# Rescheduling the first tile's write-back of split weight groups from the SBUF ring to the DRAM scratch

A Trainium2 kernel in raw Bass, reviewed for correctness before it was run.

## The reference

~~~python
import numpy as np
import jax
import jax.numpy as jnp
def _softmax(x, axis=-1):
    return jax.nn.softmax(x, axis=axis)
def _gelu(x):
    return jax.nn.gelu(x, approximate=True)
def _silu(x):
    return jax.nn.silu(x)
def _sigmoid(x):
    return jax.nn.sigmoid(x)
def _layernorm(x, axis=-1, eps=1e-05):
    m = jnp.mean(x, axis=axis, keepdims=True)
    v = jnp.var(x, axis=axis, keepdims=True)
    return (x - m) / jnp.sqrt(v + eps)
def _scatter_add(tgt, idx, src, axis=0):
    return tgt.at[idx].add(src)
def _segment_sum(src, seg, n):
    return jax.ops.segment_sum(src, seg, n)
kernel_name = 'mk_dlrm_tower_d1_rec_r8_fc21fe'
def setup_inputs(seed: int=0):
    np.random.seed(seed)
    _w = jnp.asarray
    def _rec_inputs():
        import jax
        import jax.numpy as jnp
        _tk = jax.random.key(seed)
        dense_ctx = jax.random.normal(jax.random.fold_in(_tk, 190), (2048, 16), jnp.float32)
        ids = jnp.stack([jax.random.randint(jax.random.fold_in(_tk, 200 + f), (2048,), 0, v, jnp.int32) for f, v in enumerate([1250, 1250, 1250, 1250, 125000, 125000, 125000, 1250, 1250, 1250, 12500, 1250, 12500, 1000, 1000, 1000, 12500, 1250, 1250, 1250, 12500, 12500, 1250, 1000, 1000, 1250, 1000, 1250, 12500, 1000, 1000, 1000])], axis=1)
        tbl_0 = 0.05 * jax.random.normal(jax.random.fold_in(_tk, 500 + 0), (1250, 64), jnp.float32)
        tbl_1 = 0.05 * jax.random.normal(jax.random.fold_in(_tk, 500 + 1), (1250, 64), jnp.float32)
        tbl_2 = 0.05 * jax.random.normal(jax.random.fold_in(_tk, 500 + 2), (1250, 64), jnp.float32)
        tbl_3 = 0.05 * jax.random.normal(jax.random.fold_in(_tk, 500 + 3), (1250, 64), jnp.float32)
        tbl_4 = 0.05 * jax.random.normal(jax.random.fold_in(_tk, 500 + 4), (125000, 64), jnp.float32)
        tbl_5 = 0.05 * jax.random.normal(jax.random.fold_in(_tk, 500 + 5), (125000, 64), jnp.float32)
        tbl_6 = 0.05 * jax.random.normal(jax.random.fold_in(_tk, 500 + 6), (125000, 64), jnp.float32)
        tbl_7 = 0.05 * jax.random.normal(jax.random.fold_in(_tk, 500 + 7), (1250, 64), jnp.float32)
        tbl_8 = 0.05 * jax.random.normal(jax.random.fold_in(_tk, 500 + 8), (1250, 64), jnp.float32)
        tbl_9 = 0.05 * jax.random.normal(jax.random.fold_in(_tk, 500 + 9), (1250, 64), jnp.float32)
        tbl_10 = 0.05 * jax.random.normal(jax.random.fold_in(_tk, 500 + 10), (12500, 64), jnp.float32)
        tbl_11 = 0.05 * jax.random.normal(jax.random.fold_in(_tk, 500 + 11), (1250, 64), jnp.float32)
        tbl_12 = 0.05 * jax.random.normal(jax.random.fold_in(_tk, 500 + 12), (12500, 64), jnp.float32)
        tbl_13 = 0.05 * jax.random.normal(jax.random.fold_in(_tk, 500 + 13), (1000, 64), jnp.float32)
        tbl_14 = 0.05 * jax.random.normal(jax.random.fold_in(_tk, 500 + 14), (1000, 64), jnp.float32)
        tbl_15 = 0.05 * jax.random.normal(jax.random.fold_in(_tk, 500 + 15), (1000, 64), jnp.float32)
        tbl_16 = 0.05 * jax.random.normal(jax.random.fold_in(_tk, 500 + 16), (12500, 64), jnp.float32)
        tbl_17 = 0.05 * jax.random.normal(jax.random.fold_in(_tk, 500 + 17), (1250, 64), jnp.float32)
        tbl_18 = 0.05 * jax.random.normal(jax.random.fold_in(_tk, 500 + 18), (1250, 64), jnp.float32)
        tbl_19 = 0.05 * jax.random.normal(jax.random.fold_in(_tk, 500 + 19), (1250, 64), jnp.float32)
        tbl_20 = 0.05 * jax.random.normal(jax.random.fold_in(_tk, 500 + 20), (12500, 64), jnp.float32)
        tbl_21 = 0.05 * jax.random.normal(jax.random.fold_in(_tk, 500 + 21), (12500, 64), jnp.float32)
        tbl_22 = 0.05 * jax.random.normal(jax.random.fold_in(_tk, 500 + 22), (1250, 64), jnp.float32)
        tbl_23 = 0.05 * jax.random.normal(jax.random.fold_in(_tk, 500 + 23), (1000, 64), jnp.float32)
        tbl_24 = 0.05 * jax.random.normal(jax.random.fold_in(_tk, 500 + 24), (1000, 64), jnp.float32)
        tbl_25 = 0.05 * jax.random.normal(jax.random.fold_in(_tk, 500 + 25), (1250, 64), jnp.float32)
        tbl_26 = 0.05 * jax.random.normal(jax.random.fold_in(_tk, 500 + 26), (1000, 64), jnp.float32)
        tbl_27 = 0.05 * jax.random.normal(jax.random.fold_in(_tk, 500 + 27), (1250, 64), jnp.float32)
        tbl_28 = 0.05 * jax.random.normal(jax.random.fold_in(_tk, 500 + 28), (12500, 64), jnp.float32)
        tbl_29 = 0.05 * jax.random.normal(jax.random.fold_in(_tk, 500 + 29), (1000, 64), jnp.float32)
        tbl_30 = 0.05 * jax.random.normal(jax.random.fold_in(_tk, 500 + 30), (1000, 64), jnp.float32)
        tbl_31 = 0.05 * jax.random.normal(jax.random.fold_in(_tk, 500 + 31), (1000, 64), jnp.float32)
        _rk = jax.random.fold_in(_tk, 7)
        W_top1 = 0.0441942 * jax.random.normal(jax.random.fold_in(_tk, 801), (512, 512), jnp.float32)
        W_top2 = 0.0441942 * jax.random.normal(jax.random.fold_in(_tk, 802), (512, 256), jnp.float32)
        W_top3 = 0.0625 * jax.random.normal(jax.random.fold_in(_tk, 803), (256, 1), jnp.float32)
        b_top1 = jnp.zeros((512,), jnp.float32)
        b_top2 = jnp.zeros((256,), jnp.float32)
        return (dense_ctx, ids, tbl_0, tbl_1, tbl_2, tbl_3, tbl_4, tbl_5, tbl_6, tbl_7, tbl_8, tbl_9, tbl_10, tbl_11, tbl_12, tbl_13, tbl_14, tbl_15, tbl_16, tbl_17, tbl_18, tbl_19, tbl_20, tbl_21, tbl_22, tbl_23, tbl_24, tbl_25, tbl_26, tbl_27, tbl_28, tbl_29, tbl_30, tbl_31, W_top1, b_top1, W_top2, b_top2, W_top3)
    dense_ctx, ids, tbl_0, tbl_1, tbl_2, tbl_3, tbl_4, tbl_5, tbl_6, tbl_7, tbl_8, tbl_9, tbl_10, tbl_11, tbl_12, tbl_13, tbl_14, tbl_15, tbl_16, tbl_17, tbl_18, tbl_19, tbl_20, tbl_21, tbl_22, tbl_23, tbl_24, tbl_25, tbl_26, tbl_27, tbl_28, tbl_29, tbl_30, tbl_31, W_top1, b_top1, W_top2, b_top2, W_top3 = _rec_inputs()
    def _L0_rec_setup():
        import jax, jax.numpy as jnp
        import numpy as np
        FIELDS = 32
        EMBED = 64
        BATCH = 1024
        PAIR = FIELDS * (FIELDS - 1) // 2
        def _pair_ids(fields):
            pairs = np.array([(i, j) for i in range(fields - 1) for j in range(i + 1, fields)], dtype=np.int32)
            return (jnp.asarray(pairs[:, 0]), jnp.asarray(pairs[:, 1]))
        key = jax.random.key(seed)
        k1, k2 = jax.random.split(key)
        inputs = jax.random.normal(k1, (BATCH, FIELDS, EMBED), dtype=jnp.float32)
        w = 0.05 * jax.random.normal(k2, (PAIR, EMBED, EMBED), dtype=jnp.float32)
        return {'inputs': inputs, 'w': w}
    _L0_rec_all = _L0_rec_setup()
    _L0_rec_in = {k: v for k, v in _L0_rec_all.items() if k in ('w',)}
    del _L0_rec_all
    return {'dense_ctx': dense_ctx, 'ids': ids, 'tbl_0': tbl_0, 'tbl_1': tbl_1, 'tbl_2': tbl_2, 'tbl_3': tbl_3, 'tbl_4': tbl_4, 'tbl_5': tbl_5, 'tbl_6': tbl_6, 'tbl_7': tbl_7, 'tbl_8': tbl_8, 'tbl_9': tbl_9, 'tbl_10': tbl_10, 'tbl_11': tbl_11, 'tbl_12': tbl_12, 'tbl_13': tbl_13, 'tbl_14': tbl_14, 'tbl_15': tbl_15, 'tbl_16': tbl_16, 'tbl_17': tbl_17, 'tbl_18': tbl_18, 'tbl_19': tbl_19, 'tbl_20': tbl_20, 'tbl_21': tbl_21, 'tbl_22': tbl_22, 'tbl_23': tbl_23, 'tbl_24': tbl_24, 'tbl_25': tbl_25, 'tbl_26': tbl_26, 'tbl_27': tbl_27, 'tbl_28': tbl_28, 'tbl_29': tbl_29, 'tbl_30': tbl_30, 'tbl_31': tbl_31, 'W_top1': W_top1, 'b_top1': b_top1, 'W_top2': W_top2, 'b_top2': b_top2, 'W_top3': W_top3, 'L0_rec_w': _L0_rec_in['w']}
def reference(dense_ctx, ids, tbl_0, tbl_1, tbl_2, tbl_3, tbl_4, tbl_5, tbl_6, tbl_7, tbl_8, tbl_9, tbl_10, tbl_11, tbl_12, tbl_13, tbl_14, tbl_15, tbl_16, tbl_17, tbl_18, tbl_19, tbl_20, tbl_21, tbl_22, tbl_23, tbl_24, tbl_25, tbl_26, tbl_27, tbl_28, tbl_29, tbl_30, tbl_31, W_top1, b_top1, W_top2, b_top2, W_top3, L0_rec_w):
    import jax
    import jax.numpy as jnp
    def _L0_rec_ref(inputs, w):
        import jax, jax.numpy as jnp
        import numpy as np
        FIELDS = 32
        EMBED = 64
        BATCH = 1024
        PAIR = FIELDS * (FIELDS - 1) // 2
        def _pair_ids(fields):
            pairs = np.array([(i, j) for i in range(fields - 1) for j in range(i + 1, fields)], dtype=np.int32)
            return (jnp.asarray(pairs[:, 0]), jnp.asarray(pairs[:, 1]))
        ids_x, ids_y = _pair_ids(FIELDS)
        p = inputs[:, ids_x, :]
        q = inputs[:, ids_y, :]
        pw = jnp.einsum('bpi,pij->bpj', p, w)
        out = jnp.einsum('bpj,bpj->bp', pw, q)
        return out
    e = jnp.stack([tbl_0[ids[:, 0]], tbl_1[ids[:, 1]], tbl_2[ids[:, 2]], tbl_3[ids[:, 3]], tbl_4[ids[:, 4]], tbl_5[ids[:, 5]], tbl_6[ids[:, 6]], tbl_7[ids[:, 7]], tbl_8[ids[:, 8]], tbl_9[ids[:, 9]], tbl_10[ids[:, 10]], tbl_11[ids[:, 11]], tbl_12[ids[:, 12]], tbl_13[ids[:, 13]], tbl_14[ids[:, 14]], tbl_15[ids[:, 15]], tbl_16[ids[:, 16]], tbl_17[ids[:, 17]], tbl_18[ids[:, 18]], tbl_19[ids[:, 19]], tbl_20[ids[:, 20]], tbl_21[ids[:, 21]], tbl_22[ids[:, 22]], tbl_23[ids[:, 23]], tbl_24[ids[:, 24]], tbl_25[ids[:, 25]], tbl_26[ids[:, 26]], tbl_27[ids[:, 27]], tbl_28[ids[:, 28]], tbl_29[ids[:, 29]], tbl_30[ids[:, 30]], tbl_31[ids[:, 31]]], axis=1)
    z = _L0_rec_ref(e, L0_rec_w)
    z = z.reshape(z.shape[0], -1)
    h = jnp.concatenate([z, dense_ctx], axis=1)
    h = jnp.maximum(h @ W_top1 + b_top1, 0.0)
    h = jnp.maximum(h @ W_top2 + b_top2, 0.0)
    y = h @ W_top3
    return y
_drawn_inputs = setup_inputs
def setup_inputs(seed=0):
    import zlib
    import numpy as np
    out = dict(_drawn_inputs(seed))
    spreads = {'b_top1': (0.0, 0.1), 'b_top2': (0.0, 0.1)}
    factors = {'tbl_0': 6.428,
     'tbl_1': 5.987,
     'tbl_2': 5.677,
     'tbl_3': 5.661,
     'tbl_4': 4.81,
     'tbl_5': 6.151,
     'tbl_6': 5.598,
     'tbl_7': 4.816,
     'tbl_8': 5.653,
     'tbl_9': 5.574,
     'tbl_10': 5.534,
     'tbl_11': 5.337,
     'tbl_12': 5.454,
     'tbl_13': 5.104,
     'tbl_14': 5.908,
     'tbl_15': 5.651,
     'tbl_16': 5.072,
     'tbl_17': 5.806,
     'tbl_18': 5.055,
     'tbl_19': 5.652,
     'tbl_20': 5.228,
     'tbl_21': 5.394,
     'tbl_22': 5.702,
     'tbl_23': 5.869,
     'tbl_24': 5.743,
     'tbl_25': 5.311,
     'tbl_26': 5.656,
     'tbl_27': 5.656,
     'tbl_28': 5.833,
     'tbl_29': 5.615,
     'tbl_30': 5.514,
     'tbl_31': 6.085}
    for name, (base, spread) in spreads.items():
        noise = np.random.default_rng([zlib.crc32(name.encode()), seed]).standard_normal(out[name].shape)
        drawn = base * np.exp(spread * noise) if base else spread * noise
        out[name] = jnp.asarray(drawn.astype(out[name].dtype))
    for name, factor in factors.items():
        out[name] = (out[name] * factor).astype(out[name].dtype)
    return out
~~~

## The kernel before

This version passed the check below.

~~~python
from contextlib import ExitStack
import concourse.bass as bass
import numpy as np
from concourse import mybir
FIELDS, EMBED, BATCH, DENSE = 32, 64, 2048, 16
H1, H2 = 512, 256
P = 128
TB = 512
TILES = BATCH // TB
BLOCKS = TB // P
TWINS = FIELDS // 2
def pair_row(i, j):
    return i * (2 * FIELDS - i - 1) // 2 + j - i - 1
def chunk_order():
    chunks = []
    for i in range(FIELDS - 2, -1, -1):
        chunks += [("twin", i, m) for m in range(i // 2 + 1, TWINS)]
        if i % 4 == 0:
            chunks.append(("odd", i, i // 4))
    return chunks
CHUNKS = chunk_order()
STEP = 4
STEPS = len(CHUNKS) // STEP
UNITS = len(CHUNKS) // 2
SLOTS = 32 // 2
ZBANKS = 4
TWIN_CHUNKS = [c for c in CHUNKS if c[0] == "twin"]
ODD = FIELDS // 4
LAG = 2
WG = 8
WGROUPS = len(TWIN_CHUNKS) // WG
WCOLS = WG * P
MLP = H1 // P + H2 // P + 1
def chunk_pairs(chunk):
    kind, i, m = chunk
    if kind == "twin":
        return [(i, 2 * m), (i, 2 * m + 1)]
    return [(4 * m, 4 * m + 1), (4 * m + 2, 4 * m + 3)]
def z_row(c, half):
    bank, step, group = c // (STEP * SLOTS), c % (STEP * SLOTS) // STEP, c % STEP
    return bank * P + 32 * group + 2 * step + half
def dense_row(d):
    return (ZBANKS - 1) * P + 32 * (d // 4) + 28 + d % 4
GATHER_RING, MOV_RING, W_RING, RAW_RING, PROD_RING = 8, 6, 8, 3, 6
W_AHEAD = 3
def tile_schedule(first):
    group_end = {}
    seen = 0
    for c, chunk in enumerate(CHUNKS):
        if chunk[0] == "twin":
            seen += 1
            if seen % WG == 0:
                group_end[seen // WG - 1] = c // STEP
    def arrives(k):
        return 3.12 * (k + 1) + 2.8
    if first:
        ev = [("W", 0), ("W", 1), ("T", 0), ("W", 2), ("W", 3), ("W", 4), ("T", 1), ("W", 5), ("W", 6), ("T", 2)]
    else:
        ev = [("W", 0), ("W", 1), ("W", 2), ("T", 0), ("R",), ("Z", ZBANKS - 1), ("T", 1), ("M", 0), ("T", 2),
              ("M", 1)]
    next_t, next_m, next_w, clock = 3, 2, 7 if first else W_AHEAD, arrives(2) + 2
    for t in range(STEPS):
        lowest = min(i for _, i, _ in CHUNKS[STEP * t:STEP * t + STEP])
        needed = (FIELDS - 1 - lowest) // 2
        while next_t < TWINS and (
                next_t <= needed or first and clock >= arrives(next_t) and next_t <= needed + 1
                or not first and lowest <= (35 if next_t <= 6 else 33) - 2 * next_t):
            if next_t == needed:
                clock = max(clock, arrives(next_t) + 2)
            ev.append(("T", next_t))
            next_t += 1
        ev.append(("S", t))
        clock += 1
        while next_w < WGROUPS and (next_w - W_AHEAD < 0 or group_end[next_w - W_AHEAD] <= t if not first else
                                    next_w < W_RING or group_end[next_w - W_RING] <= t - 1):
            ev.append(("W", next_w))
            next_w += 1
        if next_m < MLP:
            ev.append(("M", next_m))
            next_m += 1
        if t == MLP:
            ev.append(("D",))
        if t >= SLOTS and (t - LAG) % SLOTS == SLOTS - 1:
            ev.append(("Z", t // SLOTS - 1))
    return ev
CHUNK_OF_ODD = {m: c for c, (kind, _, m) in enumerate(CHUNKS) if kind == "odd"}
TWIN_INDEX = {c: n for n, c in enumerate(c for c, x in enumerate(CHUNKS) if x[0] == "twin")}
def last_unit_of_source(i):
    mine = [c for c, (kind, a, m) in enumerate(CHUNKS) if a == i or (kind == "odd" and i == 4 * m + 2)]
    return max(mine) // 2
def last_unit_of_group(g):
    return max(c for c, n in TWIN_INDEX.items() if n // WG == g) // 2
def mov_slot(i):
    return (FIELDS - 2 - i) % MOV_RING
def mov_uses(i):
    slot = mov_slot(i)
    per = len(range(slot, FIELDS - 1, MOV_RING))
    return per, (FIELDS - 2 - i) // MOV_RING + 1
def w_uses(g):
    return len(range(g % W_RING, WGROUPS, W_RING)), g // W_RING + 1
def tower_kernel(nc, ids, tables, dense, w_twin, w_odd, w1, b1, w2, b2, w3, out):
    fp32, f32r, i32 = mybir.dt.float32, mybir.dt.float32r, mybir.dt.int32
    ALU, ACT = mybir.AluOpType, mybir.ActivationFunctionType
    w_split = nc.dram_tensor("w_split", (WGROUPS, P, WCOLS), fp32, kind="Internal").ap()
    with ExitStack() as ctx:
        def sb(name, shape, dt=fp32):
            return ctx.enter_context(nc.sbuf_tensor(name, shape, dt))
        def ps(name, shape):
            return ctx.enter_context(nc.psum_tensor(name, shape, fp32))
        def sem(name):
            return ctx.enter_context(nc.semaphore(name))
        ids_sb = sb("ids_sb", [P, BLOCKS * FIELDS], i32)
        rows = sb("rows", [P, GATHER_RING, BLOCKS, P])
        vT = sb("vT", [P, TWINS, TB])
        v_odd = sb("v_odd", [P, 2, TB])
        halves = sb("halves", [P, 2, 2, TB], f32r)
        mov = sb("mov", [P, MOV_RING, 2, TB], f32r)
        w_raw = sb("w_raw", [EMBED, RAW_RING, WCOLS])
        w_ring = sb("w_ring", [P, W_RING, WCOLS], f32r)
        w_odd_raw = sb("w_odd_raw", [P, ODD, 2, EMBED])
        w_odd_sb = sb("w_odd_sb", [P, ODD, 3, EMBED], f32r)
        prod = sb("prod", [P, PROD_RING, 2, TB])
        sel = sb("sel", [P, SLOTS, 32])
        ident = sb("ident", [P, P])
        z_sb = sb("z_sb", [P, ZBANKS, TB])
        h1_sb = sb("h1_sb", [P, H1 // P, TB])
        h2_sb = sb("h2_sb", [P, H2 // P, TB])
        y_sb = sb("y_sb", [1, TB])
        w1_sb = sb("w1_sb", [P, ZBANKS, H1])
        w2_sb = sb("w2_sb", [P, H1 // P, H2])
        w3_sb = sb("w3_sb", [P, H2 // P])
        b1_sb = sb("b1_sb", [P, H1 // P])
        b2_sb = sb("b2_sb", [P, H2 // P])
        proj = [ps(f"proj{n}", [P, 2, TB]) for n in range(2)]
        z_ps = [ps(f"z_ps{n}", [P, TB]) for n in range(2)]
        turn_ps = ps("turn_ps", [P, TB])
        mlp_ps = ps("mlp_ps", [P, TB])
        s_passed = sem("waits_passed")
        s_ids = sem("ids_loaded")
        s_rows = [sem(f"rows_gathered{n}") for n in range(GATHER_RING)]
        s_ident = sem("ident_made")
        s_sel = sem("sel_made")
        s_par = sem("parameters_loaded")
        s_oraw = sem("w_odd_loaded")
        s_ohi = sem("w_odd_hi")
        s_olo = sem("w_odd_split")
        s_raw = [sem(f"w_raw_loaded{n}") for n in range(RAW_RING)]
        s_whi = sem("w_hi")
        s_wsp = sem("w_split_done")
        s_scr = [sem(f"w_stored{n}") for n in range(W_RING)]
        s_w = [sem(f"w_loaded{n}") for n in range(W_RING)]
        s_turn = sem("turned")
        s_vt = sem("vt_written")
        s_hi = sem("e_hi")
        s_lo = sem("e_lo")
        s_mov = [sem(f"mov_loaded{n}") for n in range(MOV_RING)]
        s_vodd = [sem(f"v_odd_loaded{n}") for n in range(2)]
        s_proj = sem("projected")
        s_prod = sem("multiplied")
        s_red = sem("reduced")
        s_z = sem("z_copied")
        s_dense = sem("dense_loaded")
        s_tower = sem("tower_summed")
        s_act = sem("tower_activated")
        s_out = sem("out_stored")
        block = ctx.enter_context(nc.Block())
        def wait(eng, s, tile, per_tile, count):
            value = tile * per_tile + count
            if not isinstance(tile, int) or value > 0:
                eng.wait_ge(s, value)
            if not isinstance(tile, int) and eng in alone:
                eng.sem_inc(s_passed, 1)
        alone = []
        def over_tiles(eng, body):
            body(0)
            with eng.Fori(1, TILES) as tile:
                body(tile)
        @block.gpsimd
        def _(pool):
            alone.append(pool)
            pool.memset(ident[:, :], 0.0).then_inc(s_ident, 1)
            pool.wait_ge(s_ident, 1)
            pool.affine_select(out=ident[:, :], in_=ident[:, :], compare_op=ALU.not_equal, fill=1.0,
                               base=0, pattern=[[-1, P]], channel_multiplier=1).then_inc(s_ident, 1)
            def body(tile):
                for n in range(GATHER_RING):
                    wait(pool, s_rows[n], tile, 2 * 128, 0)
                pool.dma_start(ids_sb[:, :], ids[tile, :, :]).then_inc(s_ids, 16)
                wait(pool, s_ids, tile, 16, 16)
                for k in range(TWINS):
                    wait(pool, s_turn, tile, TWINS, k - GATHER_RING + 1)
                    for blk in range(BLOCKS):
                        for half in range(2):
                            field = 2 * (TWINS - 1 - k) + half
                            at = blk * FIELDS + field
                            pool.indirect_dma_start(
                                rows[:, k % GATHER_RING, blk, half * EMBED:(half + 1) * EMBED], None,
                                tables[field],
                                bass.IndirectOffsetOnAxis(ap=ids_sb[:, at:at + 1], axis=0),
                            ).then_inc(s_rows[k % GATHER_RING], 16)
            over_tiles(pool, body)
        @block.sync
        def _(sp):
            alone.append(sp)
            def load_raw(g):
                if g >= RAW_RING:
                    sp.wait_ge(s_wsp, g - RAW_RING + 1)
                sp.dma_start(w_raw[:, g % RAW_RING, :], w_twin[g, :, :]).then_inc(s_raw[g % RAW_RING], 16)
            def store_split(g):
                sp.wait_ge(s_wsp, g + 1)
                sp.dma_start(w_split[g, :, :], w_ring[:, g % W_RING, :].bitcast(fp32)).then_inc(s_scr[g % W_RING], 16)
            def weights(tile, g):
                if isinstance(tile, int):
                    for n in (range(RAW_RING) if g == 0 else [g + RAW_RING - 1]):
                        if n < WGROUPS:
                            load_raw(n)
                    if g:
                        store_split(g - 1)
                    return
                before = g - W_RING if g >= W_RING else max(range(g % W_RING, WGROUPS, W_RING))
                wait(sp, s_proj, tile, UNITS, last_unit_of_group(before) + 1 - (UNITS if g < W_RING else 0))
                sp.wait_ge(s_scr[g % W_RING], 16 * w_uses(g)[1])
                sp.dma_start(w_ring[:, g % W_RING, :].bitcast(fp32), w_split[g, :, :]).then_inc(s_w[g % W_RING], 16)
            def sources(tile, k):
                m = TWINS - 1 - k
                wait(sp, s_lo, tile, TWINS, k + 1)
                for i in (2 * m + 1, 2 * m):
                    if i == FIELDS - 1:
                        continue
                    before = i + MOV_RING
                    if before <= FIELDS - 2:
                        wait(sp, s_proj, tile, UNITS, last_unit_of_source(before) + 1)
                    else:
                        before = min(x for x in range(FIELDS - 1) if mov_slot(x) == mov_slot(i))
                        wait(sp, s_proj, tile, UNITS, last_unit_of_source(before) + 1 - UNITS)
                    src = halves[(i % 2) * EMBED:(i % 2 + 1) * EMBED, k % 2, :, :].bitcast(fp32)
                    for half in range(2):
                        sp.dma_start(mov[half * EMBED:(half + 1) * EMBED, mov_slot(i), :, :].bitcast(fp32),
                                     src).then_inc(s_mov[mov_slot(i)], 16)
                if m % 2 == 0:
                    g = m // 2
                    wait(sp, s_vt, tile, TWINS, k + 1)
                    if g + 2 < ODD:
                        wait(sp, s_prod, tile, UNITS, CHUNK_OF_ODD[g + 2] // 2 + 1)
                    else:
                        wait(sp, s_prod, tile, UNITS, CHUNK_OF_ODD[g % 2] // 2 + 1 - UNITS)
                    for half in range(2):
                        sp.dma_start(v_odd[half * EMBED:(half + 1) * EMBED, g % 2, :],
                                     vT[EMBED:P, m + half, :]).then_inc(s_vodd[g % 2], 16)
            def dense_rows(tile):
                wait(sp, s_tower, tile, MLP, H1 // P - MLP)
                for q in range(4):
                    sp.dma_start(z_sb[32 * q + 28:32 * q + 32, ZBANKS - 1, :],
                                 dense[tile, 4 * q:4 * q + 4, :]).then_inc(s_dense, 16)
            def result(tile):
                wait(sp, s_act, tile, MLP, 1)
                sp.dma_start(out[tile - 1, :, :], y_sb[:, :]).then_inc(s_out, 16)
            def body(tile):
                first = isinstance(tile, int)
                for ev in tile_schedule(first):
                    if ev[0] == "W":
                        weights(tile, ev[1])
                    elif ev[0] == "T":
                        sources(tile, ev[1])
                    elif ev[0] == "D":
                        dense_rows(tile)
                    elif ev == ("M", MLP - 1) and not first:
                        result(tile)
                if first:
                    store_split(WGROUPS - 1)
            over_tiles(sp, body)
            result(TILES)
            sp.wait_ge(s_out, 16 * TILES + 16)
        @block.scalar
        def _(act):
            for half in range(2):
                act.dma_start(w_odd_raw[half * EMBED:(half + 1) * EMBED, :, :, :], w_odd).then_inc(s_oraw, 16)
            act.sem_inc(s_act, 1)
            act.sem_inc(s_out, 16)
            act.wait_ge(s_oraw, 32)
            act.wait_ge(s_ohi, 1)
            act.activation(w_odd_sb[:, :, 0:3:2, :], w_odd_raw[:, :, :, :], ACT.Copy).then_inc(s_ohi, 1)
            def load_parameters():
                act.dma_start(w1_sb[:, :, :], w1).then_inc(s_par, 16)
                act.dma_start(w2_sb[:, :, :], w2).then_inc(s_par, 16)
                act.dma_start(w3_sb[:, :], w3).then_inc(s_par, 16)
                act.dma_start(b1_sb[:, :], b1).then_inc(s_par, 16)
                act.dma_start(b2_sb[:, :], b2).then_inc(s_par, 16)
            def weights_hi(g):
                act.wait_ge(s_raw[g % RAW_RING], 16 * (g // RAW_RING + 1))
                if g >= W_RING:
                    act.wait_ge(s_proj, last_unit_of_group(g - W_RING) + 1)
                    act.wait_ge(s_scr[g % W_RING], 16 * (g // W_RING))
                act.activation(w_ring[0:EMBED, g % W_RING, :], w_raw[:, g % RAW_RING, :], ACT.Copy).then_inc(s_whi, 1)
            def turned(tile, k):
                m = TWINS - 1 - k
                wait(act, s_turn, tile, TWINS, k + 1)
                if k == 0:
                    wait(act, s_prod, tile, UNITS, 0)
                act.activation(vT[:, m, :], turn_ps[:, :], ACT.Copy).then_inc(s_vt, 1)
                before = m + 2 if k >= 2 else 1 - k
                for i in (2 * before, 2 * before + 1):
                    if i < FIELDS - 1:
                        per, use = mov_uses(i)
                        wait(act, s_mov[mov_slot(i)], tile, 32 * per, 32 * (use if k >= 2 else use - per))
                act.activation(halves[:, k % 2, 0, :], turn_ps[:, :], ACT.Copy).then_inc(s_hi, 1)
            def tower(tile, n, banks):
                mlp_ps = banks[n % len(banks)]
                wait(act, s_tower, tile, MLP, n + 1 - MLP)
                if n < H1 // P:
                    act.activation(h1_sb[:, n, :], mlp_ps[:, :], ACT.Relu,
                                   bias=b1_sb[:, n:n + 1]).then_inc(s_act, 1)
                elif n < MLP - 1:
                    c = n - H1 // P
                    act.activation(h2_sb[:, c, :], mlp_ps[:, :], ACT.Relu,
                                   bias=b2_sb[:, c:c + 1]).then_inc(s_act, 1)
                else:
                    wait(act, s_out, tile, 16, 0)
                    act.activation(y_sb[:, :], mlp_ps[0:1, :], ACT.Copy).then_inc(s_act, 1)
            def z_copy(tile, G):
                wait(act, s_red, tile, STEPS, SLOTS * (G + 1) if G < ZBANKS - 1 else 0)
                if G < ZBANKS - 1:
                    act.activation(z_sb[:, G, :], z_ps[G % 2][:, :], ACT.Copy).then_inc(s_z, 1)
                    return
                for q in range(4):
                    part = slice(32 * q, 32 * q + 28)
                    last = act.activation(z_sb[part, G, :], z_ps[G % 2][part, :], ACT.Copy)
                last.then_inc(s_z, 1)
            def body(tile):
                first = isinstance(tile, int)
                for ev in tile_schedule(first):
                    if ev[0] == "W" and first:
                        weights_hi(ev[1])
                    elif ev[0] == "T":
                        turned(tile, ev[1])
                        if first and ev[1] == TWINS - 1:
                            load_parameters()
                    elif ev[0] == "M" and not first:
                        tower(tile, ev[1], [mlp_ps])
                    elif ev[0] == "Z" and not (first and ev[1] == ZBANKS - 1):
                        z_copy(tile, ev[1])
                if first:
                    act.wait_ge(s_par, 80)
            over_tiles(act, body)
            z_copy(TILES, ZBANKS - 1)
            for n in range(MLP):
                tower(TILES, n, [mlp_ps, turn_ps])
        @block.vector
        def _(dve):
            dve.memset(w_odd_sb[:, :, :, :].bitcast(fp32), 0.0).then_inc(s_ohi, 1)
            dve.memset(sel[:, :, :], 0.0).then_inc(s_sel, 1)
            dve.wait_ge(s_sel, 1)
            flat = sel[:, :, :].rearrange("p s c -> p (s c)")
            for half in range(2):
                last = 34 * (SLOTS - 1) + half
                dve.memset(flat[half * EMBED:(half + 1) * EMBED, half:last + 1:34], 1.0).then_inc(s_sel, 1)
            dve.wait_ge(s_ohi, 2)
            dve.tensor_tensor(w_odd_sb[EMBED:P, :, 0:3:2, :], w_odd_raw[EMBED:P, :, :, :],
                              w_odd_sb[EMBED:P, :, 0:3:2, :].bitcast(fp32), ALU.subtract).then_inc(s_olo, 1)
            def weights_lo(g):
                dve.wait_ge(s_whi, g + 1)
                dve.tensor_tensor(w_ring[EMBED:P, g % W_RING, :], w_raw[:, g % RAW_RING, :],
                                  w_ring[0:EMBED, g % W_RING, :].bitcast(fp32), ALU.subtract).then_inc(s_wsp, 1)
            def lo(tile, k):
                wait(dve, s_vt, tile, TWINS, k + 1)
                wait(dve, s_hi, tile, TWINS, k + 1)
                dve.tensor_tensor(halves[:, k % 2, 1, :], vT[:, TWINS - 1 - k, :],
                                  halves[:, k % 2, 0, :].bitcast(fp32), ALU.subtract).then_inc(s_lo, 1)
            def multiply(tile, u):
                a, b = CHUNKS[2 * u], CHUNKS[2 * u + 1]
                wait(dve, s_proj, tile, UNITS, u + 1)
                before = u - PROD_RING if u >= PROD_RING else max(range(u, UNITS, PROD_RING)) - UNITS
                wait(dve, s_red, tile, STEPS, before // 2 + 1)
                if a[0] == b[0] == "twin" and a[2] < b[2]:
                    dve.tensor_tensor(prod[:, u % PROD_RING, :, :], proj[u % 2][:, :, :],
                                      vT[:, a[2]:b[2] + 1:b[2] - a[2], :], ALU.mult).then_inc(s_prod, 1)
                    return
                for n, (kind, _, m) in enumerate((a, b)):
                    if kind == "odd":
                        wait(dve, s_vodd[m % 2], tile, 32 * ODD // 2, 32 * ((ODD - 1 - m) // 2 + 1))
                    target = vT[:, m, :] if kind == "twin" else v_odd[:, m % 2, :]
                    last = dve.tensor_tensor(prod[:, u % PROD_RING, n, :], proj[u % 2][:, n, :], target, ALU.mult)
                last.then_inc(s_prod, 1)
            def body(tile):
                first = isinstance(tile, int)
                for ev in tile_schedule(first):
                    if ev[0] == "W" and first:
                        weights_lo(ev[1])
                    elif ev[0] == "T":
                        lo(tile, ev[1])
                    elif ev[0] == "S":
                        multiply(tile, 2 * ev[1])
                        multiply(tile, 2 * ev[1] + 1)
            over_tiles(dve, body)
        @block.tensor
        def _(pe):
            pe.wait_ge(s_ident, 2)
            pe.wait_ge(s_sel, 3)
            pe.wait_ge(s_olo, 1)
            def turn(tile, k):
                wait(pe, s_rows[k % GATHER_RING], tile, 2 * 128, 128 * (k // GATHER_RING + 1))
                wait(pe, s_hi, tile, TWINS, k)
                for blk in range(BLOCKS):
                    last = pe.transpose(turn_ps[:, blk * P:(blk + 1) * P],
                                        rows[:, k % GATHER_RING, blk, :], ident[:, :])
                last.then_inc(s_turn, 1)
            def weights_ready(tile, g):
                if isinstance(tile, int):
                    pe.wait_ge(s_wsp, g + 1)
                else:
                    per, use = w_uses(g)
                    wait(pe, s_w[g % W_RING], tile, 16 * per, 16 * (use - per))
            def source_ready(tile, i):
                per, use = mov_uses(i)
                wait(pe, s_mov[mov_slot(i)], tile, 32 * per, 32 * use)
            def project(tile, u):
                wait(pe, s_prod, tile, UNITS, u - 1)
                for n in range(2):
                    c = 2 * u + n
                    kind, i, m = CHUNKS[c]
                    if kind == "twin":
                        w = TWIN_INDEX[c]
                        if w % WG == 0:
                            weights_ready(tile, w // WG)
                        if m == i // 2 + 1:
                            source_ready(tile, i)
                        wt = w_ring[:, (w // WG) % W_RING, (w % WG) * P:(w % WG + 1) * P]
                        parts = [(wt, i)]
                    else:
                        if m == ODD - 1:
                            source_ready(tile, i + 2)
                        wo = w_odd_sb[:, m, :, :].rearrange("p a l -> p (a l)")
                        parts = [(wo[:, 0:P], i), (wo[:, EMBED:EMBED + P], i + 2)]
                    passes = [(wt, src, part) for wt, src in parts for part in range(2)]
                    for x, (wt, src, part) in enumerate(passes):
                        last = pe.matmul(proj[u % 2][:, n, :], lhsT=wt, rhs=mov[:, mov_slot(src), part, :],
                                         start=(x == 0), stop=(x == len(passes) - 1))
                last.then_inc(s_proj, 1)
            def reduce(tile, t, ago=0):
                bank, slot = t // SLOTS, t % SLOTS
                wait(pe, s_prod, tile, UNITS, 2 * t + 2 - ago * UNITS)
                if slot == 0:
                    wait(pe, s_z, tile, ZBANKS, bank - 1)
                for q in range(STEP):
                    last = pe.matmul(z_ps[bank % 2][32 * q:32 * q + 32, :], lhsT=sel[:, slot, :],
                                     rhs=prod[:, (2 * t + q // 2) % PROD_RING, q % 2, :],
                                     start=(slot == 0), stop=(slot == SLOTS - 1 or t == STEPS - 1))
                last.then_inc(s_red, 1)
            def last_reductions(tile):
                for t in range(STEPS - LAG, STEPS):
                    reduce(tile, t, ago=1)
            def tower(tile, n, banks):
                mlp_ps = banks[n % len(banks)]
                if len(banks) > 1 and n == H1 // P + H2 // P:
                    wait(pe, s_act, tile, MLP, n + 1 - MLP)
                wait(pe, s_act, tile, MLP, n + 2 - len(banks) - MLP)
                if n == 0:
                    pe.wait_ge(s_par, 80)
                    wait(pe, s_z, tile, ZBANKS, -1)
                if n < H1 // P:
                    for G in range(ZBANKS):
                        if n == 0 and G == ZBANKS - 1:
                            wait(pe, s_z, tile, ZBANKS, 0)
                            wait(pe, s_dense, tile, 64, 0)
                        last = pe.matmul(mlp_ps[:, :], lhsT=w1_sb[:, G, n * P:(n + 1) * P], rhs=z_sb[:, G, :],
                                         start=(G == 0), stop=(G == ZBANKS - 1))
                elif n < MLP - 1:
                    c = n - H1 // P
                    for G in range(H1 // P):
                        if len(banks) > 1 and c == 0:
                            wait(pe, s_act, tile, MLP, G + 2 - MLP)
                        last = pe.matmul(mlp_ps[:, :], lhsT=w2_sb[:, G, c * P:(c + 1) * P], rhs=h1_sb[:, G, :],
                                         start=(G == 0), stop=(G == H1 // P - 1))
                else:
                    for G in range(H2 // P):
                        last = pe.matmul(mlp_ps[0:1, :], lhsT=w3_sb[:, G:G + 1], rhs=h2_sb[:, G, :],
                                         start=(G == 0), stop=(G == H2 // P - 1))
                last.then_inc(s_tower, 1)
            def body(tile):
                first = isinstance(tile, int)
                for ev in tile_schedule(first):
                    if ev[0] == "T":
                        turn(tile, ev[1])
                    elif ev[0] == "M" and not first:
                        tower(tile, ev[1], [mlp_ps])
                    elif ev[0] == "S":
                        project(tile, 2 * ev[1])
                        if ev[1] >= LAG:
                            reduce(tile, ev[1] - LAG)
                        project(tile, 2 * ev[1] + 1)
                    elif ev[0] == "R" and not first:
                        last_reductions(tile)
            over_tiles(pe, body)
            last_reductions(TILES)
            for n in range(MLP):
                tower(TILES, n, [mlp_ps, turn_ps])
def kernel(**inputs):
    import concourse.bacc as bacc
    from concourse.bass_utils import run_bass_kernel_spmd
    a = {k: np.asarray(v) for k, v in inputs.items()}
    twin_rows = np.array([[pair_row(*p) for p in chunk_pairs(c)] for c in TWIN_CHUNKS])
    odd_rows = np.array([[pair_row(*p) for p in chunk_pairs(CHUNKS[CHUNK_OF_ODD[g]])] for g in range(ODD)])
    z_rows = np.zeros(ZBANKS * P, np.int64)
    for c, chunk in enumerate(CHUNKS):
        for half, p in enumerate(chunk_pairs(chunk)):
            z_rows[z_row(c, half)] = pair_row(*p)
    for d in range(DENSE):
        z_rows[dense_row(d)] = FIELDS * (FIELDS - 1) // 2 + d
    w = a["L0_rec_w"]
    arrays = {
        "ids": a["ids"].reshape(TILES, BLOCKS, P, FIELDS).transpose(0, 2, 1, 3).reshape(TILES, P, BLOCKS * FIELDS),
        "dense": a["dense_ctx"].reshape(TILES, TB, DENSE).transpose(0, 2, 1),
        "w_twin": w[twin_rows].reshape(WGROUPS, WG, 2, EMBED, EMBED).transpose(0, 3, 1, 2, 4)
                  .reshape(WGROUPS, EMBED, WCOLS),
        "w_odd": w[odd_rows].transpose(2, 0, 1, 3),
        "w1": a["W_top1"][z_rows].reshape(ZBANKS, P, H1).transpose(1, 0, 2),
        "b1": a["b_top1"].reshape(H1 // P, P).T,
        "w2": a["W_top2"].reshape(H1 // P, P, H2).transpose(1, 0, 2),
        "b2": a["b_top2"].reshape(H2 // P, P).T,
        "w3": a["W_top3"].reshape(H2 // P, P).T,
    }
    arrays |= {f"tbl_{f}": a[f"tbl_{f}"] for f in range(FIELDS)}
    arrays = {k: np.ascontiguousarray(v) for k, v in arrays.items()}
    nc = bacc.Bacc("TRN2", target_bir_lowering=False, num_devices=1)
    ap = {k: nc.dram_tensor(k, v.shape, mybir.dt.from_np(v.dtype), kind="ExternalInput").ap()
          for k, v in arrays.items()}
    out = nc.dram_tensor("out", (TILES, 1, TB), mybir.dt.float32, kind="ExternalOutput").ap()
    tower_kernel(nc, ap["ids"], [ap[f"tbl_{f}"] for f in range(FIELDS)], ap["dense"], ap["w_twin"], ap["w_odd"],
                 ap["w1"], ap["b1"], ap["w2"], ap["b2"], ap["w3"], out)
    r = run_bass_kernel_spmd(nc, [arrays], core_ids=[0])
    return r.results[0]["out"].reshape(BATCH, 1)
~~~

## The change

During the first batch tile the hi/lo-split weight groups must be saved to `w_split` so that later tiles can reload them. The change takes these stores out of the weight-loading event and gives them an event of their own, `K`. From step `KEEP_FROM` on, one store is issued per step, and any left over are issued at the end of the tile. The early steps, which wait for gathered rows and raw weights, then no longer share the DMA engines with the write-back traffic.

~~~diff
--- before.py
+++ after.py
@@ -41,8 +41,9 @@
     return bank * P + 32 * group + 2 * step + half
 def dense_row(d):
     return (ZBANKS - 1) * P + 32 * (d // 4) + 28 + d % 4
 GATHER_RING, MOV_RING, W_RING, RAW_RING, PROD_RING = 8, 6, 8, 3, 6
+KEEP_FROM = 8
 W_AHEAD = 3
 def tile_schedule(first):
     group_end = {}
     seen = 0
@@ -57,9 +58,9 @@
         ev = [("W", 0), ("W", 1), ("T", 0), ("W", 2), ("W", 3), ("W", 4), ("T", 1), ("W", 5), ("W", 6), ("T", 2)]
     else:
         ev = [("W", 0), ("W", 1), ("W", 2), ("T", 0), ("R",), ("Z", ZBANKS - 1), ("T", 1), ("M", 0), ("T", 2),
               ("M", 1)]
-    next_t, next_m, next_w, clock = 3, 2, 7 if first else W_AHEAD, arrives(2) + 2
+    next_t, next_m, next_w, next_k, clock = 3, 2, 7 if first else W_AHEAD, 0, arrives(2) + 2
     for t in range(STEPS):
         lowest = min(i for _, i, _ in CHUNKS[STEP * t:STEP * t + STEP])
         needed = (FIELDS - 1 - lowest) // 2
         while next_t < TWINS and (
@@ -74,15 +75,20 @@
         while next_w < WGROUPS and (next_w - W_AHEAD < 0 or group_end[next_w - W_AHEAD] <= t if not first else
                                     next_w < W_RING or group_end[next_w - W_RING] <= t - 1):
             ev.append(("W", next_w))
             next_w += 1
+        if first and t >= KEEP_FROM and next_k < next_w:
+            ev.append(("K", next_k))
+            next_k += 1
         if next_m < MLP:
             ev.append(("M", next_m))
             next_m += 1
         if t == MLP:
             ev.append(("D",))
         if t >= SLOTS and (t - LAG) % SLOTS == SLOTS - 1:
             ev.append(("Z", t // SLOTS - 1))
+    if first:
+        ev += [("K", g) for g in range(next_k, WGROUPS)]
     return ev
 CHUNK_OF_ODD = {m: c for c, (kind, _, m) in enumerate(CHUNKS) if kind == "odd"}
 TWIN_INDEX = {c: n for n, c in enumerate(c for c, x in enumerate(CHUNKS) if x[0] == "twin")}
 def last_unit_of_source(i):
@@ -213,10 +219,8 @@
                 if isinstance(tile, int):
                     for n in (range(RAW_RING) if g == 0 else [g + RAW_RING - 1]):
                         if n < WGROUPS:
                             load_raw(n)
-                    if g:
-                        store_split(g - 1)
                     return
                 before = g - W_RING if g >= W_RING else max(range(g % W_RING, WGROUPS, W_RING))
                 wait(sp, s_proj, tile, UNITS, last_unit_of_group(before) + 1 - (UNITS if g < W_RING else 0))
                 sp.wait_ge(s_scr[g % W_RING], 16 * w_uses(g)[1])
@@ -263,12 +267,12 @@
                     elif ev[0] == "T":
                         sources(tile, ev[1])
                     elif ev[0] == "D":
                         dense_rows(tile)
+                    elif ev[0] == "K":
+                        store_split(ev[1])
                     elif ev == ("M", MLP - 1) and not first:
                         result(tile)
-                if first:
-                    store_split(WGROUPS - 1)
             over_tiles(sp, body)
             result(TILES)
             sp.wait_ge(s_out, 16 * TILES + 16)
         @block.scalar
~~~

## The check

The check is the build for the chip, then a run in the instruction-level simulator with its race detector on. The run must end, and the outputs must be finite and agree with the reference within bounds. The ways it can end:

A. it passes
B. a data race: two accesses to the same memory (SBUF, PSUM or DRAM) that nothing orders, a PSUM bank conflict among them
C. a semaphore race: a wait that different increments can meet, or an increment or clear that is not ordered with a wait and can change what the wait sees
D. deadlock or hang: instructions wait on each other for ever, whether the build finds the cycle, the simulator stops, or the run times out
E. NaN or inf turns up in an output or on the way
F. wrong values: finite, but they differ from the reference by more than the check allows
G. a read of memory that was never written or still holds another tile's data, or an access out of bounds
H. the build refuses the kernel: no space, an operand or instruction that the hardware rules do not allow, or a check of the builder such as low-precision accumulation
I. the chip stops the program with an error

## The review, before the run

**What moved.** `store_split(g)` used to run on the SP queue inside `W g+1`. It now runs at event `K g`, emitted under `if first and t >= KEEP_FROM and next_k < next_w`. So `K 0` appears at t = 8, `K 1` at t = 9, and so on. Only SP acts on `K`; the other engines skip it.

**Who depends on the store.** The store's completion increments `s_scr[g % W_RING]`. In the first tile ACT reads that semaphore before it reuses a ring slot. In `weights_hi(g)`, for `g >= W_RING`, the line is `act.wait_ge(s_scr[g % W_RING], 16 * (g // W_RING))`. So `W 8` on ACT needs the store of group 0, `W 9` that of group 1, and so on. The data ordering is sound: no slot is overwritten before its store has read it. What remains is whether SP can reach the store.

**When `W 8` is emitted.** The first-tile rule is `next_w < W_RING or group_end[next_w - W_RING] <= t - 1`.
- The chunk list starts (29,15), (28,15), odd 7, two chunks of 27, two of 26, three of 25, three of 24, odd 6, four of 23.
- The eighth twin is chunk 8, so `group_end[0] = 2` and `W 8` comes at t = 3.
- The sixteenth twin is chunk 17, so `group_end[1] = 4` and `W 9` comes at t = 5.
- The twenty-fourth is chunk 25, so `W 10` comes at t = 7.
- `K 0` comes only at t = 8, after all three.

**Tracing the engines.**
- ACT passes T 0 to T 4 and arrives at `W 8`. The `s_proj` wait needs 5, which step 2 supplies. It then waits for `s_scr[0] >= 16`, which only `store_split(0)` can raise.
- DVE finishes S 3 and enters `weights_lo(8)`, where it waits for `s_whi >= 9`. ACT has supplied 8.
- SP passes `W 8`, because `load_raw(10)` needs `s_wsp >= 8`. The next SP event is T 5. By the `arrives` clock T 5 is not early at t = 4 (21.4 against 21.52), and at t = 5 it is needed, because `lowest` is 21. `sources` waits for `s_lo >= 6`, but `lo(5)` sits behind DVE's blocked `weights_lo(8)`.
- If T 5 were not there, `W 9` would stop SP anyway: `load_raw(11)` does `sp.wait_ge(s_wsp, 9)`, which is the split of group 8.
- PE runs through project(9) and turn(5), then stops in project(10) on `s_prod >= 9`; DVE has given 8. Pool stops once `s_turn` ceases to advance.

The cycle is SP (T 5) → DVE (`weights_lo(8)`) → ACT (`weights_hi(8)`) → `store_split(0)`, which is later in SP's own stream. No timing can break it. Before the change `store_split(0)` was issued at `W 1`, far ahead.

**Checked and found safe.**
- Store counts: `K` emits groups 0 to 29 once each. Slots 0–5 would receive four increments of 16 and slots 6–7 three, which agrees with `w_uses` in later tiles.
- `store_split` still waits for `s_wsp >= g + 1`, so it never reads an unsplit slot.
- `K g` always follows `W g`, by `next_k < next_w`.
- Later tiles never emit `K`, and their reload waits are unchanged. A reload waits for its own group's store but not explicitly for the last first-tile store from that slot; the passing version had the same property on the same queue.
- Raw ring, `mov`, `halves`, `vT`, `v_odd`, PSUM banks, shapes and numerics are untouched.
- Up to the stall the program performs the accesses of the passing version less the stores to `w_split`, which the first tile does not read, and at `W g` `load_raw(g + 2)` still makes the wait `s_wsp >= g` that the store made, so no new race or bad read comes first.

**Least trusted place.** `KEEP_FROM = 8` against the ring reuse that starts at t = 3. `K 0` would have to precede the first SP event that needs group 8's split.

Chances: A 2%, B 1%, C 1%, D 94%, E 0.3%, F 0.4%, G 0.6%, H 0.5%, I 0.2%.

Forecast: D

## The result

The version deadlocked.

~~~text
DeadlockException: Deadlock detected!
simulate(): machine quiescent with 32 timeline(s) still parked — deadlock:
  core 0 I-1732: parked on SemWait { wait: SyncWait { sync_type: semaphore, id: 121, ant_name: Some("w_stored0"), wait_mode: sem_ge_imm, wait_value: Some(16), wait_reg: None }, receive_overhead_ns: 8 }
  core 0 I-1734: parked on DeviceAcquire { device: Engine { engine: Activation, component: WAIT_STAGE }, role: OTHER, parts: DeviceParts { mask: 65535, mode: 0 } }
  core 0 I-1736: parked on DeviceAcquire { device: Engine { engine: Activation, component: WAIT_STAGE }, role: OTHER, parts: DeviceParts { mask: 65535, mode: 0 } }
  core 0 I-2165: parked on SemWait { wait: SyncWait { sync_type: semaphore, id: 119, ant_name: Some("w_hi"), wait_mode: sem_ge_imm, wait_value: Some(9), wait_reg: None }, receive_overhead_ns: 7 }
  core 0 I-2167: parked on DeviceAcquire { device: Engine { engine: DVE, component: WAIT_STAGE }, role: OTHER, parts: DeviceParts { mask: 65535, mode: 0 } }
  core 0 I-3603: parked on DeviceAcquire { device: Engine { engine: PE, component: WAIT_STAGE }, role: OTHER, parts: DeviceParts { mask: 65535, mode: 0 } }
  core 0 I-3603: parked on SemWait { wait: SyncWait { sync_type: semaphore, id: 150, ant_name: Some("multiplied"), wait_mode: sem_ge_imm, wait_value: Some(9), wait_reg: None }, receive_overhead_ns: 29 }
  core 0 I-3604: parked on DeviceAcquire { device: Engine { engine: PE, component: WAIT_STAGE }, role: OTHER, parts: DeviceParts { mask: 65535, mode: 0 } }
  core 0 I-3605: parked on DeviceAcquire { device: Engine { engine: PE, component: WAIT_STAGE }, role: OTHER, parts: DeviceParts { mask: 65535, mode: 0 } }
  core 0 I-3606: parked on DeviceAcquire { device: Engine { engine: PE, component: WAIT_STAGE }, role: OTHER, parts: DeviceParts { mask: 65535, mode: 0 } }
  core 0 I-3608: parked on DeviceAcquire { device: Engine { engine: PE, component: WAIT_STAGE }, role: OTHER, parts: DeviceParts { mask: 65535, mode: 0 } }
  core 0 I-3609: parked on DeviceAcquire { device: Engine { engine: PE, component: WAIT_STAGE }, role: OTHER, parts: DeviceParts { mask: 65535, mode: 0 } }
  core 0 I-3610: parked on DeviceAcquire { device: Engine { engine: PE, component: WAIT_STAGE }, role: OTHER, parts: DeviceParts { mask: 65535, mode: 0 } }
  core 0 I-3611: parked on DeviceAcquire { device: Engine { engine: PE, component: WAIT_STAGE }, role: OTHER, parts: DeviceParts { mask: 65535, mode: 0 } }
[cut]
~~~

## The repair

A later version passed the same check. Against the failing version:

~~~diff
--- before.py
+++ after.py
@@ -42,7 +42,7 @@
 def dense_row(d):
     return (ZBANKS - 1) * P + 32 * (d // 4) + 28 + d % 4
 GATHER_RING, MOV_RING, W_RING, RAW_RING, PROD_RING = 8, 6, 8, 3, 6
-KEEP_FROM = 8
+KEEP_FROM = 5
 W_AHEAD = 3
 def tile_schedule(first):
     group_end = {}
@@ -72,13 +72,13 @@
             next_t += 1
         ev.append(("S", t))
         clock += 1
-        while next_w < WGROUPS and (next_w - W_AHEAD < 0 or group_end[next_w - W_AHEAD] <= t if not first else
-                                    next_w < W_RING or group_end[next_w - W_RING] <= t - 1):
-            ev.append(("W", next_w))
-            next_w += 1
         if first and t >= KEEP_FROM and next_k < next_w:
             ev.append(("K", next_k))
             next_k += 1
+        while next_w < WGROUPS and (next_w - W_AHEAD < 0 or group_end[next_w - W_AHEAD] <= t if not first else
+                                    next_w < W_RING or group_end[next_w - W_RING] <= t - 1 and next_w - W_RING < next_k):
+            ev.append(("W", next_w))
+            next_w += 1
         if next_m < MLP:
             ev.append(("M", next_m))
             next_m += 1
~~~

## Which parts matter

Each of these was run through the same check:

- only the part of the repair at lines 45 to 45 (from `KEEP_FROM = 8`) of the failing version: deadlocked, as before
- only the part of the repair at lines 75 to 78 (from `while next_w < WGROUPS and (next_w - W_AHEAD < 0 or group_end[next_w -`) of the failing version: deadlocked, as before
- only the part of the repair at lines 82 to 82 (from `if next_m < MLP:`) of the failing version: deadlocked, as before
- the repair without its part at lines 45 to 45 (from `KEEP_FROM = 8`) of the failing version: passed the check
- the repair without its part at lines 75 to 78 (from `while next_w < WGROUPS and (next_w - W_AHEAD < 0 or group_end[next_w -`) of the failing version: deadlocked, as before
- the repair without its part at lines 82 to 82 (from `if next_m < MLP:`) of the failing version: deadlocked, as before

## Why

**The fault.** The change moved `store_split` from `W` to a new event `K`, emitted in the step loop when `first and t >= KEEP_FROM and next_k < next_w`, with any left over emitted at the end of the tile. It left the emission rule for `W` alone: `next_w < W_RING or group_end[next_w - W_RING] <= t - 1`. That rule asks whether the old group in the slot has been projected. It does not ask whether its store is already in the SP stream.

ACT does need the store. For `g >= W_RING`, `weights_hi(g)` has `act.wait_ge(s_scr[g % W_RING], 16 * (g // W_RING))`.

The eighth twin is chunk 8, so `group_end[0]` is 2 and `W 8` is emitted at t = 3. `K 0` is emitted at t = 8. Counting the `arrives` clock, T 4 comes before S 3, and T 5 comes before S 5.

**Code order in the first tile, per engine:**
- ACT: T 4, then `W 8`.
- DVE: S 3, `W 8`, S 4, T 5.
- PE: S 4, T 5, S 5.
- SP: `W 8`, T 5, `W 9`, and only later `K 0`.

**How the message arises:**
1. ACT in `weights_hi(8)` waits for `s_scr[0]` to reach 16. This is the `w_stored0` line with value 16. The holder is `store_split(0)`, at `K 0` on SP.
2. DVE in `weights_lo(8)` waits for `s_whi` to reach 9. This is the `w_hi` line. The holder is ACT's blocked activation.
3. SP, before `K 0`, reaches T 5, where `sources` waits for `s_lo` to reach 6. DVE's `lo(5)` comes after its blocked `weights_lo(8)`. That closes the cycle.
4. PE waits in `project(10)` for `s_prod` to reach 9. This is the `multiplied` line. DVE did S 0 to S 3, which is 8. PE is a victim, not a link.

**The repair.** Two hunks form one move: the old `while` at lines 75–78 is deleted, and a new one is inserted at line 82, after the `K` block. The new condition adds `next_w - W_RING < next_k`. So in the first tile `W g` with g >= 8 cannot be emitted until `K g-8` is already earlier in the schedule. SP then always meets the store before any event that depends on the refill. The wait ACT makes is now met by construction, so this cures the fault.

**What the runs decide:**
- `KEEP_FROM = 5` alone deadlocks: `K 0` moves to t = 5, still after `W 8` at t = 3 and after T 5, where SP stops.
- The repair without that line passes, so it has no part in the cure.
- Line 82 alone, or the repair without lines 75–78, keeps the old unguarded `while` ahead of `K`, so `W 8` still comes at t = 3. Both deadlock.
- Lines 75–78 alone, or the repair without line 82, leaves no loop that emits `W`. No `W` after 6 is then emitted in the first tile. Both deadlock, by reading for want of groups rather than by the original cycle; their messages are not shown.

**Not settled.** No SP entry is among the printed lines of the message, so its stop at T 5 rests on the code. No run separates the guard from the reordering. By reading, the guard is the essential part: with `K` first and no guard, `W 8` would still be at t = 3, before T 5 and before `K 0` at t = 5 or 8 (not run). The guard with the old order should also work, with `W 8` one step after `K 0` (not run).

## On a chip

The kernel would hang on a chip as well: the cycle is made of semaphore waits in the engines' own instruction streams, so no timing can release it. This rests on the code and on the Trainium skill's page "Debugging Trainium Hangs", which names an unsatisfiable set of waits as a cause of kernel hangs.

## The review in hindsight

The review forecast D, and the run confirmed it. The step that decided it was putting the two events on one scale of steps: "`W 8` comes at t = 3" against "`K 0` comes only at t = 8, after all three." It did not stop at the late store. It showed that SP could not reach the store, by walking SP's stream to T 5 and finding `lo(5)` behind DVE's blocked `weights_lo(8)`.

Its numbers match the message: `s_scr[0] >= 16` on ACT, `s_whi >= 9` on DVE, and `s_prod >= 9` in `project(10)` on PE. The SP stop at T 5 is not in the printed part of the message, though the code supports it.

Its closing line, that "`K 0` would have to precede the first SP event that needs group 8's split", is the order the repair enforces with `next_w - W_RING < next_k`. No real flaw shows.

## What to carry to other kernels

When an event that raises a semaphore is moved later in one engine's stream, list every wait on that semaphore and compare the positions of waiter and holder in the schedule. Then check what the holder's engine must pass first, and whether any of that depends on the blocked waiter. Where a ring refill waits on a store, let the rule that emits the refill test that the store has already been emitted. Moving the start step from 8 to 5 alone did not help here, while the explicit guard with the reordered events passed with either start step.
